# A change to a kernel

A Trainium2 kernel in Tile for eight cores. Each change is traced through the code before it is run; then its result is given, and at the end why.

## The inputs

From the reference program:

~~~python
kernel_name = 'mk_seq_postln_d1_jaxref_r4_dea2df'
~~~

The reference program's inputs, by name, type and shape, before any split over the cores:

~~~text
L0_attn_x: bfloat16 [4, 1024, 256]
L0_attn_norm1_w: bfloat16 [256]
L0_attn_Wx: bfloat16 [256, 256]
L0_attn_Wy: bfloat16 [256, 256]
L0_attn_conv_w: bfloat16 [4, 256]
L0_attn_conv_b: bfloat16 [256]
L0_attn_Wi: bfloat16 [256, 256]
L0_attn_Wa: bfloat16 [256, 256]
L0_attn_lam: bfloat16 [256]
L0_attn_Wo: bfloat16 [256, 256]
L0_attn_norm2_w: bfloat16 [256]
L0_attn_Wg: bfloat16 [256, 1024]
L0_attn_Wu: bfloat16 [256, 1024]
L0_attn_Wd: bfloat16 [1024, 256]
L0_ffn_W1: bfloat16 [256, 1024]
L0_ffn_b1: bfloat16 [1024]
L0_ffn_W2: bfloat16 [1024, 256]
L0_ffn_b2: bfloat16 [256]
~~~

## The kernel

This version passes the check below.

~~~python
import concourse.bass as bass
import concourse.tile as tile
from concourse import mybir
from concourse.libnrt import PhysicalAddress, get_dma_mask_from_physical, logical_to_physical_core_id
from concourse.masks import make_identity
F32 = mybir.dt.float32
BF = mybir.dt.bfloat16
ALU = mybir.AluOpType
ACT = mybir.ActivationFunctionType
AX = mybir.AxisListType
ENG = mybir.EngineType
EPS_RMS = 1e-6
EPS_LN = 1e-5
NWARM = 9
GROUPS = [list(range(8))]
def input_shard_spec():
    return {"L0_attn_x": (("core_a", "core_b"), None, None)}
class K:
    pass
def kernel(tc, ins, outs):
    nc = tc.nc
    with (
        tc.tile_pool(name="cst", bufs=1) as cst,
        tc.tile_pool(name="sb", bufs=2) as sb,
        tc.tile_pool(name="ps", bufs=1, space=bass.MemoryType.PSUM) as ps,
    ):
        recv = [cst.tile([128, 8, 6], F32, name=f"recv{c}") for c in range(2)]
        outg = [cst.tile([128, 8, 256], BF, name=f"outg{t}") for t in range(4)]
        with tc.collective(
            replica_groups=GROUPS,
            shared_outs=[r[:] for r in recv] + [o[:] for o in outg],
            sems=6,
        ) as cc:
            with tc.manual_schedule(engines={ENG.PE, ENG.Activation, ENG.Pool, ENG.SP, ENG.DVE}):
                body(tc, nc, ins, outs, cst, sb, ps, cc, recv, outg)
def body(tc, nc, ins, outs, cst, sb, ps, cc, recv, outg):
    V, S, G, T = nc.vector, nc.scalar, nc.gpsimd, nc.tensor
    out = outs[0]
    x = ins["L0_attn_x"]
    xh = cst.tile([36, 2, 256], BF, name="xh")
    V.memset(xh[:].bitcast(F32), 0.0)
    zero = cst.tile([128, 512], BF, name="zero")
    V.memset(zero[:].bitcast(F32), 0.0)
    xall = cst.tile([128, 8, 256], BF, name="xall")
    xv = x[0].rearrange("(n p) d -> p n d", p=128)
    nc.sync.dma_start(out=xall[:, 0:4, :], in_=xv[:, 0:4, :])
    veca = cst.tile([14, 128], BF, name="veca")
    vecb = cst.tile([10, 128], BF, name="vecb")
    def load_vec(eng, t, r0, nm):
        eng.dma_start(out=t, in_=ins[nm].rearrange("(k p) -> k p", p=128))
    S.preload_act_table(ACT.Sqrt)
    S.dma_start(out=veca[6:14, :], in_=ins["L0_attn_conv_w"].rearrange("t (k p) -> (t k) p", p=128))
    load_vec(S, veca[0:2, :], 0, "L0_attn_norm1_w")
    pidS = nc.scalar.partition_id()
    load_vec(S, veca[2:4, :], 0, "L0_attn_conv_b")
    load_vec(S, veca[4:6, :], 0, "L0_attn_lam")
    xseg = x[0].rearrange("(s r) d -> s r d", r=256)
    nc.sync.dma_start(out=xh[32:36, :, :], in_=x[0].rearrange("(s r) d -> r s d", r=256)[252:256, 1:3, :])
    nc.sync.dma_start(out=xh[0:4, 1, :], in_=xseg[0, 252:256, :])
    W = {}
    def load_w(key, name):
        w = ins[name]
        t = cst.tile([128, w.shape[0] // 128, w.shape[1]], BF, name="w_" + key)
        nc.sync.dma_start(out=t[:], in_=w.rearrange("(k p) n -> p k n", p=128))
        W[key] = t
    load_w("x", "L0_attn_Wx")
    nc.sync.dma_start(out=xall[:, 4:8, :], in_=xv[:, 4:8, :])
    load_w("y", "L0_attn_Wy")
    load_w("a", "L0_attn_Wa")
    load_w("i", "L0_attn_Wi")
    load_w("o", "L0_attn_Wo")
    load_w("g", "L0_attn_Wg")
    load_w("u", "L0_attn_Wu")
    load_vec(nc.sync, vecb[0:2, :], 0, "L0_attn_norm2_w")
    load_vec(nc.sync, vecb[2:10, :], 0, "L0_ffn_b1")
    b2bc = cst.tile([128, 256], BF, name="b2bc")
    nc.sync.dma_start(out=b2bc[:], in_=ins["L0_ffn_b2"].rearrange("(o n) -> o n", o=1).broadcast_to([128, 256]))
    load_w("d", "L0_attn_Wd")
    load_w("1", "L0_ffn_W1")
    load_w("2", "L0_ffn_W2")
    nhalf = cst.tile([128, 2], F32, name="nhalf")
    V.memset(nhalf[:], -0.5)
    epsr = cst.tile([128, 1], F32, name="epsr")
    V.memset(epsr[:], EPS_RMS)
    epsl = cst.tile([128, 1], F32, name="epsl")
    V.memset(epsl[:], EPS_LN)
    ms1 = [cst.tile([128, 3], F32, name=f"ms1{c}") for c in range(2)]
    V.memset(ms1[0][:], 1.0)
    hsel = cst.tile([128, 2], F32, name="hsel")
    V.memset(hsel[:, 0:1], 0.0)
    V.memset(hsel[:, 1:2], 1.0)
    ident = cst.tile([128, 128], BF, name="ident")
    make_identity(nc, ident[:])
    pidV = nc.vector.partition_id()
    half = pidV % 2
    pair = pidV // 2
    halfS = pidS % 2
    ones = cst.tile([128, 128], BF, name="ones")
    V.memset(ones[:], 1.0)
    hf = cst.tile([128, 1], F32, name="hf")
    V.tensor_copy(out=hf[:], in_=hsel[:, bass.ds(half, 1)])
    def mm_tile(nm, shape=(128, 2, 256)):
        return ps.tile(list(shape), F32, name=nm, tag="mm", bufs=4)
    def tok_tile(nm):
        return ps.tile([128, 2, 256], F32, name=nm, tag="tok", bufs=2)
    def tp_tile(nm, w=256):
        return [ps.tile([128, w], BF, name=nm, tag="tp", bufs=2) for _ in range(2)]
    wtile = [tok_tile("warm")]
    def warm(n, w=512):
        for i in range(n):
            T.matmul(wtile[0][:].rearrange("p a b -> p (a b)")[:, 0:w], lhsT=zero[:, 0:128], rhs=zero[:, 0:w], start=True, stop=True)
    warm(5)
    pidT = nc.tensor.partition_id()
    halfT = pidT % 2
    C = [K(), K()]
    for c in range(2):
        C[c].xtT = [xall[:, bass.ds(halfT * 2 + (4 * c + n), 1), :].rearrange("p a b -> p (a b)") for n in range(2)]
        C[c].xt = [xall[:, bass.ds(half * 2 + (4 * c + n), 1), :].rearrange("p a b -> p (a b)") for n in range(2)]
        C[c].xtS = [xall[:, bass.ds(halfS * 2 + (4 * c + n), 1), :].rearrange("p a b -> p (a b)") for n in range(2)]
    def stats(c):
        k = C[c]
        junk = sb.tile([128, 2, 256], BF, name="junk")
        v = c
        V.tensor_tensor_reduce(out=junk[:, v, :], in0=k.xt[v], in1=k.xt[v], scale=1.0 / 256, scalar=0.0,
                               op0=ALU.mult, op1=ALU.add, accum_out=ms1[c][:, v : v + 1])
        if c == 0:
            junkh = sb.tile([36, 256], BF, name="junkh")
            S.activation(out=junkh[:], in_=xhS, func=ACT.Square, scale=1.0 / 16, accum_out=ms1[c][0:36, 2:3])
        a = 1 - c
        S.activation(out=junk[:, a, :], in_=k.xtS[a], func=ACT.Square, scale=1.0 / 16, accum_out=ms1[c][:, a : a + 1])
    xhS = xh[:, bass.ds(halfS, 1), :].rearrange("p a b -> p (a b)")
    xhT = xh[:, bass.ds(halfT, 1), :].rearrange("p a b -> p (a b)")
    dgh = cst.tile([36, 36], BF, name="dgh")
    def diag1(c):
        k = C[c]
        k.dr = sb.tile([128, 2, 128], BF, name="dr")
        for n in range(2):
            V.tensor_scalar(out=k.dr[:, n, :], in0=ident[:], scalar1=k.r1[:, n : n + 1], scalar2=None, op0=ALU.mult)
        if c == 0:
            V.tensor_scalar(out=dgh[:], in0=ident[0:36, 0:36], scalar1=k.r1[0:36, 2:3], scalar2=None, op0=ALU.mult)
    def rstd1(c):
        k = C[c]
        if c == 0:
            k.sd = sb.tile([128, 3], F32, name="sd")
            S.activation(out=k.sd[:], in_=ms1[c][:], func=ACT.Sqrt, bias=epsr[:])
            k.r1 = sb.tile([128, 3], F32, name="rs1")
            V.reciprocal(out=k.r1[:], in_=k.sd[:])
        else:
            k.r1 = rstd_of(ms1[c][:, 0:2], EPS_RMS, 2, "1")
        diag1(c)
    def rb_mm(c):
        k = C[c]
        b = 32 * c
        k.rb = mm_tile("rb", (128, 260))
        for n in range(2):
            T.matmul(k.rb[:, 4 + n * 128 : 132 + n * 128], lhsT=ones[:], rhs=k.dr[:, n, :], start=True, stop=True)
        T.matmul(k.rb[:, 0:4], lhsT=ones[b : b + 4, :], rhs=dgh[b : b + 4, b : b + 4], start=True, stop=True)
    def rbs_(c):
        k = C[c]
        k.rbs = sb.tile([128, 260], F32, name="rbs")
        V.tensor_copy(out=k.rbs[:], in_=k.rb[:])
    def tp1(c):
        k = C[c]
        tp = tp_tile("tp1", 292)
        b = 32 * c
        for kk in range(2):
            fs = slice(kk * 128, kk * 128 + 128)
            T.transpose(tp[kk][:, 0:36], xhT[:, fs], ident[0:36, 0:36])
            for n in range(2):
                T.transpose(tp[kk][:, b + 4 + n * 128 : b + 4 + n * 128 + 128], k.xtT[n][:, fs], ident[:])
        k.tp = [t[:, b : b + 260] for t in tp]
    def vecs_a():
        vf = cst.tile([128, 14], F32, name="vfa")
        vps = ps.tile([128, 14], BF, name="vpsa", tag="mm", bufs=4)
        T.transpose(vps[:], veca[:], ident[0:14, 0:14])
        return vf, vps
    def tT(c):
        k = C[c]
        k.tT = sb.tile([128, 2, 260], BF, name="tT")
        for kk in range(2):
            V.tensor_scalar(out=k.tT[:, kk, :], in0=k.tp[kk], scalar1=n1w[:, kk : kk + 1], scalar2=None, op0=ALU.mult)
    def wx(c):
        k = C[c]
        k.xps = []
        for e in range(2):
            p = mm_tile("xps", (128, 260))
            for kk in range(2):
                T.matmul(p[:], lhsT=W["x"][:, kk, e * 128 : e * 128 + 128], rhs=k.tT[:, kk, :], start=kk == 0, stop=kk == 1)
            k.xps.append(p)
    def xev(c):
        k = C[c]
        k.xs = sb.tile([128, 2, 260], F32, name="xs")
        for e in range(2):
            V.tensor_copy(out=k.xs[:, e, :], in_=k.xps[e][:])
    def xb(c, e):
        k = C[c]
        if e == 0:
            k.xb = sb.tile([128, 2, 260], BF, name="xb")
        if c == 0:
            V.tensor_tensor(out=k.xb[:, e, :], in0=k.xs[:, e, :], in1=k.rb[:], op=ALU.mult)
        else:
            V.tensor_tensor(out=k.xb[:, e, :], in0=k.xps[e][:], in1=k.rbs[:], op=ALU.mult)
    def conv(c):
        k = C[c]
        k.cps = []
        for e in range(2):
            p = mm_tile("cps", (128, 256))
            for t in range(4):
                T.matmul(p[:], lhsT=dg[:, e, t, :], rhs=k.xb[:, e, t + 1 : t + 257], start=t == 0, stop=t == 3)
            k.cps.append(p)
    def proj(w, rhs, nm, alloc=None):
        p = (alloc or mm_tile)(nm)
        for e in range(2):
            for kk in range(2):
                T.matmul(p[:, e, :], lhsT=W[w][:, kk, e * 128 : e * 128 + 128], rhs=rhs(kk), start=kk == 0, stop=kk == 1)
        return p
    main = slice(4, 260)
    def y_mm(c):
        k = C[c]
        k.yp = proj("y", lambda kk: k.tT[:, kk, main], "yp", tok_tile if c == 0 else mm_tile)
    def xc_(c, es=(0, 1)):
        k = C[c]
        if 0 in es:
            k.xc = sb.tile([128, 2, 256], BF, name="xc")
        for e in es:
            if c == 0 and e == 1:
                S.activation(out=k.xc[:, e, :], in_=k.cps[e][:], func=ACT.Identity, bias=cb[:, e : e + 1])
                continue
            V.tensor_scalar(out=k.xc[:, e, :], in0=k.cps[e][:], scalar1=cb[:, e : e + 1], scalar2=None, op0=ALU.add)
    def zr_mm(c):
        k = C[c]
        k.zr = []
        for e in range(2):
            p = mm_tile("zr", (128, 256))
            for kk in range(2):
                T.matmul(p[:], lhsT=W["a"][:, kk, e * 128 : e * 128 + 128], rhs=k.xc[:, kk, :], start=kk == 0, stop=kk == 1)
            k.zr.append(p)
    def zi_mm(c):
        k = C[c]
        k.zi = proj("i", lambda kk: k.xc[:, kk, :], "zi")
    def y_evac0():
        k = C[0]
        k.y = sb.tile([128, 2, 256], BF, name="y")
        V.tensor_tensor(out=k.y[:], in0=k.yp[:], in1=k.rbs[:, main].unsqueeze(1).broadcast_to([128, 2, 256]), op=ALU.mult)
    def q0():
        k = C[0]
        y2 = sb.tile([128, 2, 256], BF, name="y2")
        G.tensor_tensor(out=y2[:], in0=k.y[:], in1=k.y[:], op=ALU.mult)
        G.tensor_scalar(out=y2[:], in0=y2[:], scalar1=0.044715, scalar2=1.0, op0=ALU.mult, op1=ALU.add)
        k.q = sb.tile([128, 2, 256], BF, name="q")
        G.tensor_tensor(out=k.q[:], in0=y2[:], in1=k.y[:], op=ALU.mult)
    def act_tr(c):
        k = C[c]
        k.tr = sb.tile([128, 2, 256], F32, name="tr")
        k.ti = sb.tile([128, 2, 256], BF, name="ti")
        k.a = sb.tile([128, 2, 256], F32, name="a")
        k.sm = sb.tile([128, 2], F32, name="sm")
        for e in range(2):
            if c == 0:
                S.activation(out=k.tr[:, e, :], in_=k.zr[e][:], func=ACT.Tanh, scale=0.5)
            else:
                S.activation(out=k.tr[:, e, :], in_=k.zr[e][:], func=ACT.Tanh, scale=0.5, accum_out=k.sm[:, e : e + 1])
    def act_a(c, e):
        k = C[c]
        S.activation(out=k.a[:, e, :], in_=k.tr[:, e, :], func=ACT.Exp, scale=sp4[:, e : e + 1], bias=sp4[:, e : e + 1])
    def act_ti(c):
        k = C[c]
        S.activation(out=k.ti[:], in_=k.zi[:], func=ACT.Tanh, scale=0.5)
    def parg1():
        k = C[1]
        k.parg = sb.tile([128, 2], F32, name="parg")
        V.scalar_tensor_tensor(out=k.parg[:], in0=k.sm[:], scalar=256.0, in1=sp4[:], op0=ALU.add, op1=ALU.mult)
    def pexp1():
        S.activation(out=C[1].snd[:, 4:6], in_=C[1].parg[:], func=ACT.Exp)
    def m_sq(c, e, eng=None):
        k = C[c]
        if e == 0:
            k.m = sb.tile([128, 2, 256], F32, name="m")
        if eng is not None:
            eng.tensor_tensor(out=k.m[:, e, :], in0=k.a[:, e, :], in1=k.a[:, e, :], op=ALU.mult)
        else:
            V.scalar_tensor_tensor(out=k.m[:, e, :], in0=k.a[:, e, :], scalar=1.0, in1=k.a[:, e, :], op0=ALU.mult, op1=ALU.mult)
    def m_fix(c):
        k = C[c]
        V.tensor_scalar(out=k.m[:], in0=k.m[:], scalar1=1.0, scalar2=-1e-12, op0=ALU.subtract, op1=ALU.min)
    def dve_u(c):
        k = C[c]
        k.u = sb.tile([128, 2, 256], BF, name="u")
        V.scalar_tensor_tensor(out=k.u[:], in0=k.ti[:], scalar=1.0, in1=k.xc[:], op0=ALU.add, op1=ALU.mult)
    def act_sqrt(c):
        k = C[c]
        k.s = sb.tile([128, 2, 256], BF, name="s")
        for e in range(2):
            S.activation(out=k.s[:, e, :], in_=k.m[:, e, :], func=ACT.Sqrt, scale=-0.25)
    def scan_(c):
        k = C[c]
        k.b = sb.tile([128, 2, 256], BF, name="b")
        k.hl = sb.tile([128, 2, 256], F32, name="hl")
        for e in range(2):
            V.tensor_tensor(out=k.b[:, e, :], in0=k.s[:, e, :], in1=k.u[:, e, :], op=ALU.mult)
        for e in range(2):
            V.tensor_tensor_scan(out=k.hl[:, e, :], data0=k.a[:, e, :], data1=k.b[:, e, :], initial=0.0, op0=ALU.mult, op1=ALU.add)
        V.tensor_copy(out=k.snd[:, 0:2], in_=k.hl[:, :, 255])
        inc = cc.remote_dma_broadcast_einops(recv[c][:], k.snd[:], remote_sem=cc.sems[c], repeat="R p f -> S p R f")
        cc.wait_inc(cc.sems[c], inc, acquire=[recv[c][:]])
    def carry(c):
        k = C[c]
        rv = recv[c][:].rearrange("p (b h) f -> p b (h f)", h=2)[:, bass.ds(pair, 1), :].rearrange("p a f -> p (a f)")
        k.cv = sb.tile([128, 2], F32, name="carry")
        V.tensor_scalar(out=k.cv[:], in0=rv[:, 0:2], scalar1=hf[:], scalar2=None, op0=ALU.mult)
    def rescan(c, n, w=128):
        k = C[c]
        if n == 0:
            k.hs = sb.tile([128, 2, 256], BF, name="hs")
            k.hy = sb.tile([128, 2, 256], BF, name="hy")
        lo = n * w
        sl = slice(lo, lo + w)
        for e in range(2):
            init = k.cv[:, e : e + 1] if n == 0 else k.hs[:, e, lo - 1 : lo]
            V.tensor_tensor_scan(out=k.hs[:, e, sl], data0=k.a[:, e, sl], data1=k.b[:, e, sl], initial=init, op0=ALU.mult, op1=ALU.add)
        V.tensor_tensor(out=k.hy[:, :, sl], in0=k.hs[:, :, sl], in1=k.w[:, :, sl], op=ALU.mult)
    def carry1():
        k = C[1]
        rv = recv[1][:].rearrange("p (b h) f -> p b (h f)", h=2)[:, bass.ds(pair, 1), :].rearrange("p a f -> p (a f)")
        LA, PA, HB = rv[:, 0:2], rv[:, 4:6], rv[:, 8:10]
        sel = sb.tile([128, 2, 2], F32, name="sel")
        V.tensor_tensor(out=sel[:, 1, :], in0=PA, in1=HB, op=ALU.mult)
        V.tensor_copy(out=sel[:, 0, :], in_=HB)
        V.tensor_tensor(out=sel[:, 1, :], in0=sel[:, 1, :], in1=LA, op=ALU.add)
        cv = sel[:, bass.ds(half, 1), :].rearrange("p a f -> p (a f)")
        k.cv = cv
    def th0():
        k = C[0]
        k.th = sb.tile([128, 2, 256], BF, name="th")
        S.activation(out=k.th[:], in_=k.q[:], func=ACT.Tanh, scale=0.7978845608028654)
    def w0():
        k = C[0]
        k.w = sb.tile([128, 2, 256], BF, name="wy")
        G.tensor_scalar(out=k.th[:], in0=k.th[:], scalar1=0.5, scalar2=0.5, op0=ALU.mult, op1=ALU.add)
        for n in range(2):
            sl = slice(n * 128, n * 128 + 128)
            G.tensor_tensor(out=k.w[:, :, sl], in0=k.th[:, :, sl], in1=k.y[:, :, sl], op=ALU.mult)
    def y_evac1():
        k = C[1]
        k.yr = sb.tile([128, 2, 256], F32, name="yr")
        S.activation(out=k.yr[:], in_=k.yp[:], func=ACT.Copy)
    def y_scale1():
        k = C[1]
        k.y = sb.tile([128, 2, 256], BF, name="y")
        G.tensor_tensor(out=k.y[:], in0=k.yr[:], in1=k.rbs[:, main].unsqueeze(1).broadcast_to([128, 2, 256]), op=ALU.mult)
    def yg1():
        k = C[1]
        k.w = sb.tile([128, 2, 256], BF, name="wy")
        S.activation(out=k.w[:], in_=k.y[:], func=ACT.Gelu_apprx_tanh)
    def hfin0():
        V.tensor_copy(out=C[1].snd[:, 2:4], in_=C[0].hs[:, :, 255])
    def rstd_of(ms, eps, w, nm):
        ve = sb.tile([128, w], F32, name="ve" + nm)
        r = sb.tile([128, w], F32, name="rs" + nm)
        G.tensor_scalar(out=ve[:], in0=ms, scalar1=eps, scalar2=None, op0=ALU.add)
        G.tensor_tensor(out=r[:], in0=ve[:], in1=nhalf[:, 0:w], op=ALU.pow)
        return r
    def mix(c, n, p, last):
        k = C[c]
        sl = slice(n * 128, n * 128 + 128)
        for kk in range(2):
            T.matmul(p, lhsT=k.hy[:, kk, sl], rhs=W["o"][:, kk, :], start=False, stop=last and kk == 1)
    def wo(c, n):
        k = C[c]
        if n == 0:
            k.h1 = {}
            k.ms2 = sb.tile([128, 2], F32, name="ms2")
        tag, nb = ("tok", 2) if c == 0 else ("mm", 4)
        k.h1[n] = ps.tile([128, 256], F32, name="h1", tag=tag, bufs=nb)[:]
        p = k.h1[n]
        T.matmul(p, lhsT=ident[:], rhs=k.xtT[n], start=True, stop=False)
        mix(c, n, p, True)
        junk = sb.tile([128, 256], BF, name="junk2")
        S.activation(out=junk[:], in_=p, func=ACT.Square, scale=1.0 / 16, accum_out=k.ms2[:, n : n + 1])
    def un(c, n):
        k = C[c]
        if n == 0:
            k.un = sb.tile([128, 2, 256], BF, name="un")
            k.tp2 = tp_tile("tp2", 256)
        r = rstd_of(k.ms2[:, n : n + 1], EPS_RMS, 1, "2")
        if n == 0 or c == 0:
            V.tensor_scalar(out=k.un[:, n, :], in0=k.h1[n], scalar1=r[:], scalar2=None, op0=ALU.mult)
        else:
            S.activation(out=k.un[:, n, :], in_=k.h1[n], func=ACT.Copy, scale=r[:])
        for kk in range(2):
            T.transpose(k.tp2[kk][:, n * 128 : n * 128 + 128], k.un[:, n, kk * 128 : kk * 128 + 128], ident[:])
    def uT(c):
        k = C[c]
        k.uT = sb.tile([128, 2, 256], BF, name="uT")
        for kk in range(2):
            if c == 0:
                V.tensor_scalar(out=k.uT[:, kk, :], in0=k.tp2[kk][:], scalar1=n2w[:, kk : kk + 1], scalar2=None, op0=ALU.mult)
            else:
                S.activation(out=k.uT[:, kk, :], in_=k.tp2[kk][:], func=ACT.Copy, scale=n2w[:, kk : kk + 1])
    def gu_mm(c, jj):
        k = C[c]
        if jj == 0:
            k.act = sb.tile([128, 8, 256], BF, name="act")
        k.g = mm_tile("gp")
        k.u = mm_tile("up")
        for wt, p in (("g", k.g), ("u", k.u)):
            for j in range(2):
                J = (jj * 2 + j) * 128
                for kk in range(2):
                    T.matmul(p[:, j, :], lhsT=W[wt][:, kk, J : J + 128], rhs=k.uT[:, kk, :], start=kk == 0, stop=kk == 1)
    def gu_act(c, jj):
        k = C[c]
        gg = sb.tile([128, 2, 256], BF, name="gg", bufs=3)
        S.activation(out=gg[:], in_=k.g[:], func=ACT.Gelu_apprx_tanh)
        V.tensor_tensor(out=k.act[:, jj * 2 : jj * 2 + 2, :], in0=k.u[:], in1=gg[:], op=ALU.mult)
    def gu(c, jj):
        gu_mm(c, jj)
        gu_act(c, jj)
    def ln_stats(src, n, mv):
        st = sb.tile([128, 6], F32, name="st")
        V.bn_stats(out=st[:], in_=src)
        V.bn_aggr(out=mv[:, n, :], in_=st[:])
    def r0(c, n):
        k = C[c]
        if n == 0:
            k.h1s = sb.tile([128, 2, 256], F32, name="h1s")
            k.r0 = sb.tile([128, 2, 256], BF, name="r0")
        S.activation(out=k.h1s[:, n, :], in_=k.h1[n], func=ACT.Copy)
        G.tensor_tensor(out=k.r0[:, n, :], in0=k.h1s[:, n, :], in1=k.xtG[n], op=ALU.add)
    def down(c, n, lo=0, hi=8):
        k = C[c]
        if lo == 0:
            if n == 0:
                k.r1p = {}
            k.r1p[n] = ps.tile([128, 256], F32, name="r1p", tag="tok", bufs=2)
        for j in range(lo, hi):
            T.matmul(k.r1p[n][:], lhsT=k.act[:, j, n * 128 : n * 128 + 128], rhs=W["d"][:, j, :], start=j == 0, stop=False)
        if hi == 8:
            T.matmul(k.r1p[n][:], lhsT=ident[:], rhs=k.r0[:, n, :], start=False, stop=True)
    def ln1(c, n):
        k = C[c]
        if n == 0:
            k.mv1 = sb.tile([128, 2, 2], F32, name="mv")
            k.x1 = sb.tile([128, 2, 256], BF, name="x1")
            k.r3 = {}
        ln_stats(k.r1p[n][:], n, k.mv1)
        k.r3[n] = rstd_of(k.mv1[:, n, 1:2], EPS_LN, 1, "3") if c == 0 else sd_act(k.mv1[:, n, 1:2], "3")
    def sd_act(ms, nm):
        sd = sb.tile([128, 1], F32, name="sd" + nm)
        S.activation(out=sd[:], in_=ms, func=ACT.Sqrt, bias=epsl[:])
        return sd
    def recip(d, n):
        r = sb.tile([128, 1], F32, name="rrec", bufs=4)
        V.reciprocal(out=r[:], in_=d[n][:])
        d[n] = r
    def x1n(c, n):
        k = C[c]
        V.tensor_scalar(out=k.x1[:, n, :], in0=k.r1p[n][:], scalar1=k.mv1[:, n, 0:1], scalar2=k.r3[n][:], op0=ALU.subtract, op1=ALU.mult)
    def x1tp(c, n):
        k = C[c]
        if n == 0:
            k.x1b = sb.tile([128, 2, 256], BF, name="x1b")
        G.tensor_tensor(out=k.x1b[:, n, :], in0=k.x1[:, n, :], in1=b2bc[:], op=ALU.add)
        if n == 0:
            k.tp3 = tp_tile("tp3", 256)
        for kk in range(2):
            T.transpose(k.tp3[kk][:, n * 128 : n * 128 + 128], k.x1[:, n, kk * 128 : kk * 128 + 128], ident[:])
    def x1T(c):
        k = C[c]
        k.x1T = sb.tile([128, 2, 256], BF, name="x1T")
        V.tensor_copy(out=k.x1T[:, 0, :], in_=k.tp3[0][:])
        S.activation(out=k.x1T[:, 1, :], in_=k.tp3[1][:], func=ACT.Copy)
    def w1(c, jj):
        k = C[c]
        if jj == 0:
            k.h = sb.tile([128, 8, 256], BF, name="h")
        p = mm_tile("hp")
        for j in range(2):
            J = (jj * 2 + j) * 128
            for kk in range(2):
                T.matmul(p[:, j, :], lhsT=W["1"][:, kk, J : J + 128], rhs=k.x1T[:, kk, :], start=kk == 0, stop=kk == 1)
        for j in range(2):
            a = jj * 2 + j
            if (c == 0 and jj >= 2) or (c == 1 and jj != 3):
                S.activation(out=k.h[:, a, :], in_=p[:, j, :], func=ACT.Relu, bias=b1[:, a : a + 1])
            else:
                V.tensor_scalar(out=k.h[:, a, :], in0=p[:, j, :], scalar1=b1[:, a : a + 1], scalar2=0.0, op0=ALU.add, op1=ALU.max)
    def w2(c, n, lo=0, hi=8):
        k = C[c]
        if lo == 0:
            if n == 0:
                k.op = {}
                k.mv2 = sb.tile([128, 2, 2], F32, name="mv2")
            tag, nb = ("tok", 2) if c == 0 else ("mm", 4)
            k.op[n] = ps.tile([128, 256], F32, name="op", tag=tag, bufs=nb)
        p = k.op[n]
        for j in range(lo, hi):
            T.matmul(p[:], lhsT=k.h[:, j, n * 128 : n * 128 + 128], rhs=W["2"][:, j, :], start=j == 0, stop=False)
        if hi == 8:
            T.matmul(p[:], lhsT=ident[:], rhs=k.x1b[:, n, :], start=False, stop=True)
    def ln2(c, n):
        k = C[c]
        if n == 0:
            k.r4 = {}
        ln_stats(k.op[n][:], n, k.mv2)
        k.r4[n] = rstd_of(k.mv2[:, n, 1:2], EPS_LN, 1, "4") if c == 0 else sd_act(k.mv2[:, n, 1:2], "4")
    def fin(c, n):
        k = C[c]
        t = 2 * c + n
        o = sb.tile([128, 256], BF, name="o", bufs=4)
        V.tensor_scalar(out=o[:], in0=k.op[n][:], scalar1=k.mv2[:, n, 0:1], scalar2=k.r4[n][:], op0=ALU.subtract, op1=ALU.mult)
        send_to_rank0(t, o)
    def send_to_rank0(t, o):
        cs = cc.sems[2 + t]
        for arm in tc.SwitchCoreId([ENG.Pool], n=512):
            me = arm.logical % 8
            phys = [
                logical_to_physical_core_id(arm.logical - me + r, arm.node_id_4, trn_type="TRN2") for r in range(8)
            ]
            masks = [get_dma_mask_from_physical(p, phys[0]) for p in phys]
            pa = PhysicalAddress.from_phys(phys[0])
            if me == 0:
                G.tensor_copy(out=outg[t][:, 0, :], in_=o[:])
                cc.wait_inc(cs, sum(bin(m).count("1") for m in masks[1:]), acquire=[outg[t][:]])
                continue
            cc.remote_dma(
                outg[t][:, me, :],
                o[:],
                remote_sem=cs,
                pid=pa.pnc,
                routing_id=pa.rid,
                dma_engine_mask=masks[me],
            )
    def store(c, n):
        t = 2 * c + n
        ov = out.rearrange("b (c h n p) d -> c n p b h d", c=2, h=2, n=2)[c, n]
        og = outg[t][:].rearrange("p (b h) d -> p b h d", h=2)
        for h in range(2):
            nc.sync.dma_start(out=ov[:, :, h, :], in_=og[:, :, h, :])
    for c in range(2):
        C[c].snd = cst.tile([128, 6], F32, name=f"snd{c}")
        V.memset(C[c].snd[:], 0.0)
    stats(0)
    vfa, vpsa = vecs_a()
    n1w, cb, lam = vfa[:, 0:2], vfa[:, 2:4], vfa[:, 4:6]
    V.tensor_copy(out=vfa[:], in_=vpsa[:])
    tp1(0)
    warm(1)
    tT(0)
    rstd1(0)
    spl = cst.tile([128, 2], F32, name="spl")
    S.activation(out=spl[:], in_=lam, func=ACT.Softplus)
    S.preload_act_table(ACT.Exp)
    dg = cst.tile([128, 2, 4, 128], BF, name="dg")
    cw = vfa[:, 6:14].rearrange("p (t e) -> p e t", e=2)
    for e in range(2):
        G.tensor_tensor(
            out=dg[:, e, :, :],
            in0=ident[:].unsqueeze(1).broadcast_to([128, 4, 128]),
            in1=cw[:, e, :].unsqueeze(2).broadcast_to([128, 4, 128]),
            op=ALU.mult,
        )
    pidG = nc.gpsimd.partition_id()
    halfG = pidG % 2
    for c in range(2):
        C[c].xtG = [xall[:, bass.ds(halfG * 2 + (4 * c + n), 1), :].rearrange("p a b -> p (a b)") for n in range(2)]
    wx(0)
    rb_mm(0)
    xev(0)
    xb(0, 0)
    xb(0, 1)
    y_mm(0)
    conv(0)
    tp1(1)
    rbs_(0)
    xc_(0)
    tT(1)
    stats(1)
    y_evac0()
    sp4 = cst.tile([128, 2], F32, name="sp4")
    V.tensor_scalar(out=sp4[:], in0=spl[:], scalar1=-4.0, scalar2=None, op0=ALU.mult)
    zr_mm(0)
    zi_mm(0)
    wx(1)
    rstd1(1)
    q0()
    act_tr(0)
    act_a(0, 0)
    act_a(0, 1)
    act_ti(0)
    S.preload_act_table(ACT.Sqrt)
    rb_mm(1)
    y_mm(1)
    vpsb = ps.tile([128, 10], BF, name="vpsb", tag="tp", bufs=2)
    T.transpose(vpsb[:], vecb[:], ident[0:10, 0:10])
    m_sq(0, 0)
    m_sq(0, 1)
    rbs_(1)
    m_fix(0)
    xb(1, 0)
    xb(1, 1)
    conv(1)
    vfb = cst.tile([128, 10], F32, name="vfb")
    V.tensor_copy(out=vfb[:], in_=vpsb[:])
    n2w, b1 = vfb[:, 0:2], vfb[:, 2:10]
    dve_u(0)
    act_sqrt(0)
    S.preload_act_table(ACT.Exp)
    scan_(0)
    xc_(1)
    warm(8)
    th0()
    w0()
    y_evac1()
    zr_mm(1)
    zi_mm(1)
    wtile[0] = mm_tile("warm2")
    act_tr(1)
    act_a(1, 0)
    m_sq(1, 0, G)
    carry(0)
    rescan(0, 0)
    warm(2)
    act_a(1, 1)
    wo(0, 0)
    parg1()
    rescan(0, 1)
    warm(1)
    act_ti(1)
    wo(0, 1)
    pexp1()
    S.preload_act_table(ACT.Sqrt)
    y_scale1()
    hfin0()
    m_sq(1, 1)
    m_fix(1)
    warm(4)
    un(0, 0)
    dve_u(1)
    act_sqrt(1)
    S.preload_act_table(ACT.Gelu_apprx_tanh)
    warm(1)
    un(0, 1)
    uT(0)
    warm(1)
    scan_(1)
    gu(0, 0)
    yg1()
    gu(0, 1)
    r0(0, 0)
    r0(0, 1)
    carry1()
    rescan(1, 0, 256)
    gu(0, 2)
    gu(0, 3)
    down(0, 0, 0, 3)
    wo(1, 0)
    wo(1, 1)
    down(0, 0, 3, 8)
    un(1, 0)
    down(0, 1, 0, 3)
    un(1, 1)
    ln1(0, 0)
    uT(1)
    down(0, 1, 3, 8)
    x1n(0, 0)
    r0(1, 0)
    r0(1, 1)
    ln1(0, 1)
    gu(1, 0)
    x1n(0, 1)
    gu(1, 1)
    x1tp(0, 0)
    gu(1, 2)
    x1tp(0, 1)
    x1T(0)
    gu(1, 3)
    S.preload_act_table(ACT.Sqrt)
    w1(0, 0)
    w1(0, 1)
    down(1, 0)
    ln1(1, 0)
    down(1, 1)
    recip(C[1].r3, 0)
    ln1(1, 1)
    x1n(1, 0)
    recip(C[1].r3, 1)
    x1n(1, 1)
    w1(0, 2)
    w1(0, 3)
    x1tp(1, 0)
    w2(0, 0)
    x1tp(1, 1)
    x1T(1)
    w2(0, 1)
    ln2(0, 0)
    w1(1, 0)
    ln2(0, 1)
    fin(0, 0)
    w1(1, 1)
    w1(1, 2)
    fin(0, 1)
    w1(1, 3)
    w2(1, 0)
    ln2(1, 0)
    w2(1, 1)
    recip(C[1].r4, 0)
    ln2(1, 1)
    fin(1, 0)
    recip(C[1].r4, 1)
    fin(1, 1)
    pidP = nc.sync.partition_id()
    with tc.If(pidP == 0):
        for c in range(2):
            for n in range(2):
                store(c, n)
~~~

## The check

Each version is built for the chip and then run in the instruction-level simulator with its race detector on. The run must end, and the outputs must be finite and agree with the reference within bounds. A version can fail by a data race, a semaphore race, a deadlock, NaN or inf, wrong values, a read of memory that it has not written, or a refusal by the build. The simulator fills memory that was never written with NaN and refuses most reads of bytes that still belong to an earlier tile. Tile gives a tile its slot at its first write; tiles of one tag take their slots in the order in which the code first writes them, while other ready work may be reordered; a deadlock over slots is found when the kernel is built. The race detector takes semaphore waits and drains, with what follows from them, as order. Queue order serves between TensorE's matmuls and transposes, except in the row-tile case below; on another engine it does not order a compute instruction's write after an earlier compute instruction's read, whatever the distance. It also counts as data races, when nothing orders them, two engines on one PSUM bank and 32-partition quadrant, reads included; two matmuls from different row tiles of one tiling mode into one bank and quadrant; and two Pool instructions in which different Q7 cores both read or both write the same 16 partitions, the cores being counted from each operand's start partition. A wait on an engine's compute instruction covers its earlier compute instructions. Most reads of SBUF or PSUM bytes last written under another tensor's name are refused, padding included.

## Change 1, to the kernel above

~~~diff
--- before.py
+++ after.py
@@ -44,19 +44,18 @@
     xall = cst.tile([128, 8, 256], BF, name="xall")
     xv = x[0].rearrange("(n p) d -> p n d", p=128)
     nc.sync.dma_start(out=xall[:, 0:4, :], in_=xv[:, 0:4, :])
-    veca = cst.tile([14, 128], BF, name="veca")
+    vecn = cst.tile([2, 128], BF, name="vecn")
+    vecw = cst.tile([8, 128], BF, name="vecw")
+    vecl = cst.tile([4, 128], BF, name="vecl")
     vecb = cst.tile([10, 128], BF, name="vecb")
-    def load_vec(eng, t, r0, nm):
+    def load_vec(eng, t, nm):
         eng.dma_start(out=t, in_=ins[nm].rearrange("(k p) -> k p", p=128))
     S.preload_act_table(ACT.Sqrt)
-    S.dma_start(out=veca[6:14, :], in_=ins["L0_attn_conv_w"].rearrange("t (k p) -> (t k) p", p=128))
-    load_vec(S, veca[0:2, :], 0, "L0_attn_norm1_w")
-    pidS = nc.scalar.partition_id()
-    load_vec(S, veca[2:4, :], 0, "L0_attn_conv_b")
-    load_vec(S, veca[4:6, :], 0, "L0_attn_lam")
     xseg = x[0].rearrange("(s r) d -> s r d", r=256)
+    load_vec(nc.sync, vecn[:], "L0_attn_norm1_w")
+    nc.sync.dma_start(out=xh[0:4, 1, :], in_=xseg[0, 252:256, :])
     nc.sync.dma_start(out=xh[32:36, :, :], in_=x[0].rearrange("(s r) d -> r s d", r=256)[252:256, 1:3, :])
-    nc.sync.dma_start(out=xh[0:4, 1, :], in_=xseg[0, 252:256, :])
+    nc.sync.dma_start(out=vecw[:], in_=ins["L0_attn_conv_w"].rearrange("t (k p) -> (t k) p", p=128))
     W = {}
     def load_w(key, name):
         w = ins[name]
@@ -71,8 +70,8 @@
     load_w("o", "L0_attn_Wo")
     load_w("g", "L0_attn_Wg")
     load_w("u", "L0_attn_Wu")
-    load_vec(nc.sync, vecb[0:2, :], 0, "L0_attn_norm2_w")
-    load_vec(nc.sync, vecb[2:10, :], 0, "L0_ffn_b1")
+    load_vec(nc.sync, vecb[0:2, :], "L0_attn_norm2_w")
+    load_vec(nc.sync, vecb[2:10, :], "L0_ffn_b1")
     b2bc = cst.tile([128, 256], BF, name="b2bc")
     nc.sync.dma_start(out=b2bc[:], in_=ins["L0_ffn_b2"].rearrange("(o n) -> o n", o=1).broadcast_to([128, 256]))
     load_w("d", "L0_attn_Wd")
@@ -91,7 +90,10 @@
     V.memset(hsel[:, 1:2], 1.0)
     ident = cst.tile([128, 128], BF, name="ident")
     make_identity(nc, ident[:])
+    load_vec(G, vecl[0:2, :], "L0_attn_lam")
+    load_vec(G, vecl[2:4, :], "L0_attn_conv_b")
     pidV = nc.vector.partition_id()
+    pidS = nc.scalar.partition_id()
     half = pidV % 2
     pair = pidV // 2
     halfS = pidS % 2
@@ -109,9 +111,10 @@
     def warm(n, w=512):
         for i in range(n):
             T.matmul(wtile[0][:].rearrange("p a b -> p (a b)")[:, 0:w], lhsT=zero[:, 0:128], rhs=zero[:, 0:w], start=True, stop=True)
-    warm(5)
     pidT = nc.tensor.partition_id()
     halfT = pidT % 2
+    T.matmul(wtile[0][:, 0, :], lhsT=zero[:, bass.ds(halfT * 128, 128)], rhs=zero[:, 0:256], start=True, stop=True)
+    warm(3)
     C = [K(), K()]
     for c in range(2):
         C[c].xtT = [xall[:, bass.ds(halfT * 2 + (4 * c + n), 1), :].rearrange("p a b -> p (a b)") for n in range(2)]
@@ -169,11 +172,12 @@
             for n in range(2):
                 T.transpose(tp[kk][:, b + 4 + n * 128 : b + 4 + n * 128 + 128], k.xtT[n][:, fs], ident[:])
         k.tp = [t[:, b : b + 260] for t in tp]
-    def vecs_a():
-        vf = cst.tile([128, 14], F32, name="vfa")
-        vps = ps.tile([128, 14], BF, name="vpsa", tag="mm", bufs=4)
-        T.transpose(vps[:], veca[:], ident[0:14, 0:14])
-        return vf, vps
+    vps = mm_tile("vps", (128, 14))
+    vf = cst.tile([128, 14], F32, name="vf")
+    def vec_tp(t, lo):
+        n = t.shape[0]
+        T.matmul(vps[:, lo : lo + n], lhsT=t[:], rhs=ident[0:n, 0:n], start=True, stop=True)
+        V.tensor_copy(out=vf[:, lo : lo + n], in_=vps[:, lo : lo + n])
     def tT(c):
         k = C[c]
         k.tT = sb.tile([128, 2, 260], BF, name="tT")
@@ -541,18 +545,16 @@
         C[c].snd = cst.tile([128, 6], F32, name=f"snd{c}")
         V.memset(C[c].snd[:], 0.0)
     stats(0)
-    vfa, vpsa = vecs_a()
-    n1w, cb, lam = vfa[:, 0:2], vfa[:, 2:4], vfa[:, 4:6]
-    V.tensor_copy(out=vfa[:], in_=vpsa[:])
+    n1w, lam, cb = vf[:, 0:2], vf[:, 10:12], vf[:, 12:14]
+    vec_tp(vecn, 0)
     tp1(0)
     warm(1)
     tT(0)
+    vec_tp(vecw, 2)
     rstd1(0)
-    spl = cst.tile([128, 2], F32, name="spl")
-    S.activation(out=spl[:], in_=lam, func=ACT.Softplus)
-    S.preload_act_table(ACT.Exp)
+    S.preload_act_table(ACT.Softplus)
     dg = cst.tile([128, 2, 4, 128], BF, name="dg")
-    cw = vfa[:, 6:14].rearrange("p (t e) -> p e t", e=2)
+    cw = vf[:, 2:10].rearrange("p (t e) -> p e t", e=2)
     for e in range(2):
         G.tensor_tensor(
             out=dg[:, e, :, :],
@@ -566,6 +568,10 @@
         C[c].xtG = [xall[:, bass.ds(halfG * 2 + (4 * c + n), 1), :].rearrange("p a b -> p (a b)") for n in range(2)]
     wx(0)
     rb_mm(0)
+    vec_tp(vecl, 10)
+    spl = cst.tile([128, 2], F32, name="spl")
+    S.activation(out=spl[:], in_=lam, func=ACT.Softplus)
+    S.preload_act_table(ACT.Exp)
     xev(0)
     xb(0, 0)
     xb(0, 1)
~~~

### Trace

1. The hunks in order.
- Loads: `veca` [14,128] becomes `vecn` [2,128], `vecw` [8,128] and `vecl` [4,128]. `load_vec` loses `r0`. The scalar-queue loads go, with `vecn`, `vecw` and both `xh` halos now on `nc.sync`, in a new order.
- `vecb` calls: the argument `0` is dropped.
- After `make_identity`: two Pool DMAs fill `vecl[0:2]` (lam) and `vecl[2:4]` (conv_b). `pidS` moves here.
- Warm-up: `warm(5)` becomes one matmul with `lhsT=zero[:, bass.ds(halfT * 128, 128)]` plus `warm(3)`, after `pidT`.
- `vecs_a` becomes one F32 PSUM tile `vps` [128,14], tag "mm", an F32 SBUF tile `vf`, and `vec_tp`.
- Main sequence: three `vec_tp` calls at columns 0, 2 and 10. The Softplus activation moves behind `rb_mm(0)`, with a `preload_act_table(ACT.Softplus)` ahead of it.

2. Names. Does any old name survive? `veca`, `vfa`, `vpsa` and `vecs_a` have no reader left: `cw` reads `vf[:, 2:10]`, and `n1w`, `lam`, `cb` are slices of `vf`. All five `load_vec` calls pass three arguments. `xseg` is defined before `in_=xseg[0, 252:256, :]`. `pidS` precedes `halfS = pidS % 2`, and `xhS` and `xtS` are built after that. `t.shape[0]` is taken from a tile, giving 2, 8 and 4. No name is unbound.

3. Loads. `vecn` is filled whole by one DMA of 256 elements seen as (2,128). `vecw` gets 4 taps times 2 blocks, 8 rows. `vecl` gets rows 0-1 and 2-3, so every row is written under its own name. The Pool DMAs are plain SBUF loads, which the Trainium skill's DMA page lists among those issued from GpSimd; neither asks for a transpose. They have no earlier user of `vecl` to wait for. The scalar-queue loads removed had waits only on `veca`, which has gone too.

4. Halo loads. `xh[0:4, 1, :]` and `xh[32:36, :, :]` touch disjoint partitions, so swapping them changes no byte. Both still follow the full `V.memset(xh[:].bitcast(F32), 0.0)` in the code, and overlap with that write gives Tile the dependency. Slot 0 of rows 0-3 stays zero, as intended for the even half.

5. Warm-up matmul. With halfT 0 or 1 the slice of `zero` is columns 0-127 or 128-255 of 512, in bounds. `zero` is fully memset. The output `wtile[0][:, 0, :]` is 256 fp32 in one bank, and lhsT has 128 columns, so 128 output partitions. A register-offset operand on TensorE is of the same kind as `xtT`, read by transposes and by `wo`. The following `warm(3)` matmuls write the same bank on TensorE with 128 contraction rows, one row tile, so queue order serves. Nothing reads the warm results.

6. Legality of `vec_tp`. First call: lhsT [2,128], rhs `ident[0:2,0:2]`, output `vps[:, 0:2]`, so the product is the transpose, [128,2] fp32. Second: K=8, columns 2:10. Third: K=4, columns 10:14. All operands start at partition 0 and are bf16; the output is F32 in PSUM. Each output element is one bf16 value times 1 plus products with zeros, exact in fp32. The copy into `vf` is fp32, so the values match the former bf16 transpose.

7. Accumulation bits. Does `start=True` on the second call harm columns 0:2? By the Trainium skill's PSUM page, the first-matmul flag clears bits over the bank and leaves the data alone. Each group is a single matmul with start and stop, so no open partial sum exists in that bank. Columns 0:2 have been copied out before then in any case, as the next step shows.

8. Bank conflict on `vps`. V reads `vps[:, 0:2]`, and TensorE next writes `vps[:, 2:10]`: disjoint columns, but one bank and all four quadrants. Could they overlap in time? Both are accesses to one tensor, and Tile serializes any same-bank pair of two engines within a tensor, so the second matmul waits for the first copy. For the third there is also a chain: `rb_mm(0)` waits for `k.dr` from V, and the `diag1` instructions follow the second copy on V, so TensorE has already waited past that copy before writing columns 10:14. No collision is left.

9. Slots of tag "mm", bufs=4. First writes run `vps`, `xps` e=0, `xps` e=1, `rb`: four tiles, exactly four slots, with `vps` still live. Then `vec_tp(vecl, 10)` writes the already placed `vps` and needs no new slot. `y_mm(0)` uses "tok". The fifth "mm" tile is the first `cps` of `conv(0)`, which needs a release; the last reader of `vps` is the copy of columns 10:14, before `xev(0)` on V. The second `cps` can take `xps` e=0, read last by `xev(0)`. Had `vec_tp(vecl)` come after `conv(0)`, `vps` would still be live there and the two `cps` could take the slots of the two `xps`, read last by `xev(0)`; it comes before. The tile count is that of the old code, as `vpsa` also took one slot. PSUM stays 4+2+2 = 8 banks.

10. Cycle check by engine.
- TensorE: vecn, tp1(0), warm, vecw, wx(0), rb, vecl, y, conv.
- V: copy vecn, tT(0), copy vecw, reciprocal, diag1, copy vecl, xev, xb.
- S: Squares, Sqrt, table, Softplus, table.
- Pool: identity, two DMA issues, dg.

The edges: copy vecn waits vecn; tT waits tp1; vecw waits copy vecn; copy vecw waits vecw; wx waits tT; rb waits diag1, which waits Sqrt on S; copy vecl waits vecl; Softplus waits copy vecl; dg waits copy vecw; conv waits dg and xb. Every edge points to something earlier. The `vecl` DMAs are issued on Pool before dg, so vecl does not wait on anything later. No loop forms.

11. Contents of `vf`. `n1w` 0:2 comes from norm1. `cw` 2:10 holds row t*2+k, read as "(t e)" with e=k, which is right. `vecl` rows 0-1 are lam, landing in 10:12, and rows 2-3 are conv_b, landing in 12:14; `lam = vf[:, 10:12]` and `cb = vf[:, 12:14]` match. A swap of these two was the suspicion, and it closes here. Readers come after writers in the code: `tT(0)` after the first copy, dg after the second, Softplus and `xc_(0)` after the third. Later copies write columns that no earlier instruction has read, so no write-after-read arises on V or against Pool's dg read.

12. Activation tables. The new Softplus preload sits after the Sqrt of `rstd1(0)`. Softplus then runs, and Exp is preloaded after it, as formerly. `sp4` on V reads `spl` much later, after `y_evac0()`, so the later Softplus still precedes it in the code. No Sqrt falls between the Softplus preload and the later `S.preload_act_table(ACT.Sqrt)`; `stats(1)` uses Square, and `rstd1(1)` uses Pool's `pow`.

13. Weighing. No fault is met. The riskiest new access is the TensorE write of `vps[:, 2:10]` beside V's read of `vps[:, 0:2]` in the same bank; the common tensor `vps[:, lo : lo + n]` lets the bank-level dependency close it. Next is the long life of `vps` across `wx(0)` and `rb_mm(0)`, which fills four slots of four and frees one before `conv(0)`. What remains is builder behaviour for the Pool DMAs. The forecast is a pass.

Verdict before the run: it passes the check (chance of passing: 88 in 100).

### Result

The version passed the check.

## Why change 1 passed

A near version read memory that it had not written, or went out of bounds:

~~~text
concourse.bass_interp.WorkerFailure: Worker process crashed during simulation: 1 (exit code 1), 2 (exit code 1), 3 (exit code 1), 4 (exit code 1), 5 (exit code 1), 6 (exit code 1), 7 (exit code 1), 8 (exit code 1)
Worker 1 raised RuntimeError: Attempt to read data for sbuf tensor vf_190 (id: 40) accessed memory that's uninitialized
(The other workers' errors are in this exception's `raised`, and on stderr.)
~~~

From that version to this one:

~~~diff
--- before.py
+++ after.py
@@ -554,7 +554,4 @@
     rstd1(0)
     S.preload_act_table(ACT.Softplus)
-    spl = cst.tile([128, 2], F32, name="spl")
-    S.activation(out=spl[:], in_=lam, func=ACT.Softplus)
-    S.preload_act_table(ACT.Exp)
     dg = cst.tile([128, 2, 4, 128], BF, name="dg")
     cw = vf[:, 2:10].rearrange("p (t e) -> p e t", e=2)
@@ -573,4 +570,7 @@
     rb_mm(0)
     vec_tp(vecl, 10)
+    spl = cst.tile([128, 2], F32, name="spl")
+    S.activation(out=spl[:], in_=lam, func=ACT.Softplus)
+    S.preload_act_table(ACT.Exp)
     xev(0)
     xb(0, 0)
~~~

The place most easily broken is the order of `vec_tp(vecl, 10)` and the Softplus activation. `lam` is now `vf[:, 10:12]`, and those columns are written only by the third call, through `V.tensor_copy(out=vf[:, lo : lo + n], in_=vps[:, lo : lo + n])`. Before the change one copy, `V.tensor_copy(out=vfa[:], in_=vpsa[:])`, filled all fourteen columns ahead of Softplus, so its position mattered less.

The version that passed writes `vec_tp(vecl, 10)` first and `S.activation(out=spl[:], in_=lam, func=ACT.Softplus)` after it. Tile takes a dependency from accesses already traced, so the read waits for the copy.

The near version has the activation directly behind `S.preload_act_table(ACT.Softplus)`, ahead of `vec_tp(vecl, 10)`. At that point only columns 0:2 and 2:10 of `vf` have a traced writer, so nothing makes the read wait for 10:12. Its message, a read of uninitialized `vf_190`, names the tensor but not the reader. The two versions differ only in the place of the lines shown, and the activation is the only reader of `vf` among them, so it is the reader that failed. The deciding rule, that a read in program order depends only on earlier writes, comes from the code's order and Tile's dependency tracking, and the message agrees.

The trace in hindsight. The forecast was right. Step 11 decided it: it lists the readers of `vf` after their writers in the code, "Softplus and `xc_(0)` after the third", which is exactly the order that the near version breaks. Step 13, though, ranks as riskiest the "TensorE write of `vps[:, 2:10]`" and then the long life of `vps`; the near run failed on `vf` instead, a place closed in step 11 but not ranked. The result settles the open doubt over builder behaviour for the Pool DMAs in the build and simulator; nothing shown here was run on the chip.

To carry over. When one whole-tile copy is split into several column copies, list each slice's reader and check that the copy filling those columns stands earlier in the code.
